# A change to a kernel

A Trainium2 kernel in raw Bass. Each change is traced through the code before it is run; then its result is given, and at the end why.

## The inputs

From the reference program:

~~~python
kernel_name = 'mk_adaln_attn_ffn_d1_seqx_r4_091a1c'
~~~

The reference program's inputs, by name, type and shape:

~~~text
x: float32 [32, 64, 1024]
itok_B_8_3872: int32 [32]
itok_B_0_15: int32 [32]
L0_cond_log_dt: float32 [64]
L0_cond_C: float32 [64, 64, 2]
L0_cond_log_A_real: float32 [64, 64]
L0_cond_A_imag: float32 [64, 64]
L0_cond_D: float32 [64]
L0_attn_Wq: float32 [1024, 1024]
L0_attn_Wk: float32 [256, 1024]
L0_attn_Wv: float32 [256, 1024]
L0_attn_Wo: float32 [1024, 1024]
L0_cond2_weights: float32 [16, 64, 64]
L0_ffn_W_base: float32 [1024, 1024]
L0_ffn_gate_W: float32 [8, 1024]
L0_ffn_A: float32 [8, 8, 1024]
L0_ffn_B: float32 [8, 1024, 8]
~~~

## The kernel

This version passes the check below. Parts that the changes do not touch are left out, as marked.

~~~python
from contextlib import ExitStack
import concourse.bass as bass
import numpy as np
from concourse import mybir
F32 = mybir.dt.float32
F32R = mybir.dt.float32r
I32 = mybir.dt.int32
U32 = mybir.dt.uint32
ALU = mybir.AluOpType
ACT = mybir.ActivationFunctionType
AX_X = mybir.AxisListType.X
P = 128
NB, S, L = 32, 64, 1024
TOK = NB * S
NJ = L // P
NMODE = 64
HD, NKV, REP = 32, 8, 4
# ... lines 18 to 21 left out
NPROJ = NE + NE * RANK
NBASE = NPROJ + L
# ... lines 24 to 26 left out
HB = 32
HGRP = 8
NHG = S // HGRP
HALF = P // 2
GP = HGRP // 2
KROW = P - 1 + L
ROUND = 12582912.0
# ... lines 34 to 48 left out
NCONST = _layout(("ident", P), ("cos", S), ("sin", S), ("causal", S), ("pos", NJ), ("step", HB),
                 ("off", 3), ("off_rad", 3), ("half_pi", 1), ("chan", 1), ("iota8", NE))
def constants():
# ... lines 52 to 56 left out
    put("ident", np.eye(P))
# ... lines 58 to 66 left out
    put("step", np.arange(HB)[None, :])
    im = (p >= NMODE)[:, None]
    off = np.concatenate([np.where(im, 0.5, 0.25), np.where(im, 0.25, 0.0), np.where(im, 0.0, 0.25)], axis=1)
    put("off", off)
    put("off_rad", off * SIN_SCALE)
# ... lines 72 to 75 left out
def across(ap, n):
    return ap.unsqueeze(1).to_broadcast([ap.shape[0], n, ap.shape[1]])
def along(ap, n):
    return ap.unsqueeze(2).to_broadcast([ap.shape[0], ap.shape[1], n])
def build(nc, x_conv, x_nat, lens, cond, modes, d_skip,
          w_qk, w_v, w_o, w_cond, w_ffn, w_b, consts, out):
    ctx = ExitStack()
    with ctx:
        def sb(name, shape, dt=F32, stack=ctx):
            return stack.enter_context(nc.sbuf_tensor(name, shape, dt))
        def signal(name):
            return ctx.enter_context(nc.semaphore(name))
        def signals(name, ring):
            return [signal(f"{name}{i}") for i in range(ring)]
        kpad = nc.dram_tensor("kpad", [S, KROW + 1], F32, kind="Internal")
# ... lines 91 to 93 left out
        x1_dram = nc.dram_tensor("x1_scratch", [TOK, L], F32, kind="Internal").ap()
        ps = ctx.enter_context(nc.psum_tensor("ps", [P, 8, 512], F32))
        cst = sb("cst", [P, NCONST])
        def C(name):
            at, n = CONSTS[name]
            return cst[:, at:at + n]
        s12 = ExitStack()
        y = [sb(f"y_{n}", [P, NJ, NB, S], F32R, s12) for n in ("hi", "lo")]
        WR = 3
        W_FIRST = 6
        wraw = sb("wraw", [P, WR, NJ * P], F32, s12)
        wsp = [sb(f"w12_{n}", [P, WR, NJ * P], F32R, s12) for n in ("hi", "lo")]
        s1 = ExitStack()
        TR = 3
        toep = sb("toep", [P, TR, L + HALF], F32, s1)
        XH, XR = 2, 2
        xc = sb("xc", [P, XR, 2, XH, NJ * NB], F32, s1)
# ... lines 111 to 116 left out
        d_at = sb("d_at", [P, NHG, 2], F32, s1)
        zeros = ym[0:S, 0, 0, 0:P - 1]
        GC = HGRP * HB
        ph = sb("ph", [P, 2, GC], F32, s1)
        mg = sb("mg", [P, 2, GC], F32, s1)
        rn = sb("rn", [P, 3, GC], F32, s1)
        ltab, rtab = ph[:, 0, :], ph[:, 1, :]
        ksb = sb("ksb", [P, 2, 2, GP * HB], F32, s1)
        s1.close()
        s2 = ExitStack()
        RR = 2
        rot = sb("rot", [P, RR, 512], F32, s2)
        rc = sb("rc", [P, RR, 512], F32, s2)
        SR = 3
        rf = sb("rf", [P, SR, 512], F32, s2)
        q_0 = sb("q_0", [P, 2, NQT, S], F32, s2)
        kc = sb("kc", [P, 2, NG, P], F32, s2)
        VR = 4
        vc = sb("vc", [P, VR, 4, 4, HD], F32, s2)
        CR = 3
        sc = sb("sc", [P, CR, 1024], F32, s2)
        stat = sb("stat", [P, CR, 3, 16], F32, s2)
        causal = sb("causal", [P, REP, S], F32, s2)
# ... lines 140 to 145 stand in the diff
            n = upto - sum(used.get(stack, []))
            take(stack, name, [P, n])
        def take(stack, name, shape, dt=F32):
            used.setdefault(stack, []).append(int(np.prod(shape[1:])))
            return sb(name, shape, dt, stack)
        Y_END = 2 * NJ * NB * S
        W_PART = WR * NJ * P
        ROPE_AT = Y_END + 3 * W_PART
        Q_AT = ROPE_AT + (2 * RR + SR) * 512
        QTOK = TOK // 4
        y_cols = [p[:].rearrange("p j b s -> p j (b s)") for p in y]
        def wo(part, t):
            return y_cols[part][:, 2 * (t % 4):2 * (t % 4) + 2, t // 4 * QTOK:(t // 4 + 1) * QTOK]
        over = ExitStack()
        take(over, "y_hi_again", [P, Y_END // 2])
# ... lines 161 to 164 left out
        def ot(part, i):
            return y_cols[part][:, 2 * (i % 2):2 * (i % 2) + 2, 2 * QTOK:3 * QTOK]
        s3 = ExitStack()
        def spare(name, part, j, shape):
            fill(s3, f"before_{name}", (part * NJ + j) * 4 * QTOK + 2 * QTOK)
            return take(s3, name, shape)
        xr = [spare(f"xr_{n}", 0, 4 + n, [P, L]) for n in range(3)]
        craw = spare("craw", 0, 7, [P, NPAIR, S])
        pr = spare("pr", 1, 4, [P, 2, 512])
        x1_first = spare("x1_0", 1, 5, [P, L])
# ... lines 175 to 183 left out
        x1_late = [take(s4, f"x1_{n}", [P, L]) for n in (2, 3)]
# ... lines 185 to 189 left out
        bexp_hi = take(s4, "bexp_hi", [2 * NH, L], F32R)
        bexp_lo = take(s4, "bexp_lo", [2 * NH, L], F32R)
        bexp_raw = take(s4, "bexp_raw", [2 * NH, L])
# ... lines 193 to 201 left out
        x1 = [x1_first, take(s4, "x1_1", [P, L])] + x1_late
# ... lines 203 to 213 left out
        s5.close()
        ld_cst, ld_prm, ld_len, ld_d = signal("ld_cst"), signal("ld_prm"), signal("ld_len"), signal("ld_d")
        ld_cond, ld_cmix = signal("ld_cond"), signal("ld_cmix")
        st_zero, st_first, st_k = signal("st_zero"), signals("st_first", GP), signals("st_k", 2 * XH)
        ld_near, ld_mid = signal("ld_near"), signal("ld_mid")
        ld_toep, ld_xc = signals("ld_toep", TR), signals("ld_xc", XR)
        ld_w = signals("ld_w", WR)
        st_stg = signals("st_stg", SR)
        ld_w3, ld_q, ld_k = signals("ld_w3", NQT), signals("ld_q", 2), signals("ld_k", 2)
        ld_v, ld_x = signals("ld_v", VR), signals("ld_x", 3)
        st_x1, st_last = signals("st_x1", 3), signal("st_last")
        ld_w4, ld_p4 = signals("ld_w4", NJ), signal("ld_p4")
        ld_x1, st_out = signals("ld_x1", 4), signals("st_out", 4)
        a_set, v_set, v_rho, v_ang, v_cs = [signal(n) for n in (
            "a_set", "v_set", "v_rho", "v_ang", "v_cs")]
# ... lines 229 to 234 stand in the diff
            "pe_k", "v_kl", "v_ke", "v_k")]
        pe_conv, v_mask, a_yhi, g_ylo = [signal(n) for n in (
            "pe_conv", "v_mask", "a_yhi", "g_ylo")]
        a_whi, g_wlo, pe_unit = [signal(n) for n in (
            "a_whi", "g_wlo", "pe_unit")]
        pe_v, v_v = signal("pe_v"), signal("v_v")
        pe_m, v_rot, v_rcos, g_rsin, g_rsum = [signal(n) for n in (
            "pe_m", "v_rot", "v_rcos", "g_rsin", "g_rsum")]
        a_w3, v_w3, g_w3 = [signal(n) for n in (
            "a_w3", "v_w3", "g_w3")]
        pe_s, v_sc, v_max, g_sub, a_exp, v_sum, v_rec, g_prob = [signal(n) for n in (
            "pe_s", "v_sc", "v_max", "g_sub", "a_exp", "v_sum", "v_rec", "g_prob")]
        v_pt, pe_o, a_othi, v_otlo, pe_y, a_pr, g_x1 = [signal(n) for n in (
            "v_pt", "pe_o", "a_othi", "v_otlo", "pe_y", "a_pr", "g_x1")]
        a_p4, g_p4, a_w4, v_w4 = [signal(n) for n in (
            "a_p4", "g_p4", "a_w4", "v_w4")]
        pe_mix, a_xfhi, v_xflo = [signal(n) for n in (
            "pe_mix", "a_xfhi", "v_xflo")]
        pe_f, v_gate, a_gate, v_h, pe_ht, a_hthi, v_htlo, pe_out, v_out = [signal(n) for n in (
            "pe_f", "v_gate", "a_gate", "v_h", "pe_ht", "a_hthi", "v_htlo", "pe_out", "v_out")]
        v_causal = signal("v_causal")
        v_wts, v_base = signal("v_wts"), signal("v_base")
        def bank(n):
            return ps[:, n, :]
# ... lines 259 to 261 left out
        def M(name):
            return t64[:, names64.index(name), :]
        LOGDT, LOGA, AIM, CRE, CIM = (prm[:, i, :] for i in range(5))
        def load_parameters(sp):
            for half in (slice(0, NMODE), slice(NMODE, P)):
                sp.dma_start(prm[half, :, :], modes).then_inc(ld_prm, 16)
            sp.dma_start(cst[:], consts).then_inc(ld_cst, 16)
            sp.wait_ge(g_zero, 2)
            sp.dma_start(kpad.ap()[:, 0:P - 1], zeros).then_inc(st_zero, 16)
            skip = d_skip.rearrange("(a g u k) -> k a g u", a=1, u=2, k=GP)
            for k in range(GP):
                sp.dma_start(d_at[k * HB:k * HB + 1, :, :], skip[k], allow_slow_non_contiguous=True).then_inc(ld_d, 16)
            sp.dma_start(len_i[:], lens.partition_broadcast(P)).then_inc(ld_len, 16)
            load_x_conv(sp, 0)
        def decay_rates(act):
# ... lines 277 to 281 left out
            act.activation(M("tanh"), M("rho"), ACT.Tanh, scale=0.5).then_inc(a_set, 1)
            act.activation(M("den"), M("ar"), ACT.Square).then_inc(a_set, 1)
            act.activation(M("aim2"), AIM, ACT.Square).then_inc(a_set, 1)
        def magnitudes(act, g):
            for i in range(2):
                act.wait_ge(g_mag, 2 * g + i + 1)
                act.activation(mg[:, i, :], mg[:, i, :], ACT.Exp).then_inc(a_mag, 1)
        def step_of(g):
            return g + 1
        def step_heads(step):
            return slice(step * GP, (step + 1) * GP) if step < 2 else slice((step - 1) * HGRP, step * HGRP)
        def step_cols(step):
            return slice(step * P, (step + 1) * P) if step < 2 else slice(0, GC)
        def sines(act, step):
            act.wait_ge(v_round, 3 * (step + 1))
            part = step_cols(step)
            for i in range(3):
                act.activation(rn[:, i, part], rn[:, i, part], ACT.Sin, scale=-SIN_SCALE,
                                          bias=C("off_rad")[:, i:i + 1]).then_inc(a_sin, 1)
        def first_magnitudes_and_sines(act):
            magnitudes(act, 0)
            act.wait_ge(v_ang, 1)
            act.wait_ge(ld_cst, 16)
            act.activation(M("sh"), M("r"), ACT.Sin, scale=0.5).then_inc(a_set, 1)
            act.activation(M("ch"), M("r"), ACT.Sin, scale=0.4999998, bias=C("half_pi")).then_inc(a_set, 1)
# ... lines 307 to 312 stand in the diff
                gp.wait_ge(g_rtab, 2)
            hs = slice(g * HGRP, (g + 1) * HGRP)
            for i, r in enumerate(("rho32", "rho")):
                gp.tensor_tensor(mg[:, i, :].rearrange("p (h s) -> p h s", s=HB), along(M(r)[:, hs], HB),
                                            across(C("step"), HGRP), ALU.mult).then_inc(g_mag, 1)
        def first_exponents(gp):
            gp.memset(zeros, 0.0).then_inc(g_zero, 1)
            gp.memset(d_at[:], 0.0).then_inc(g_zero, 1)
            gp.wait_ge(ld_cst, 16)
# ... lines 322 to 332 stand in the diff
            gp.wait_ge(g_set, link.n)
        link.n = 0
        def first_factors(gp):
            gp.wait_ge(a_set, 6)
            gp.tensor_tensor(M("den"), M("den"), M("aim2"), ALU.add).then_inc(g_den, 1)
            gp.tensor_tensor(M("em"), M("e1"), M("tanh"), ALU.mult)
            gp.tensor_tensor(M("u"), AIM, CRE, ALU.mult)
            gp.tensor_tensor(M("ua"), M("ar"), CIM, ALU.mult)
            link(gp, gp.tensor_tensor(M("w"), AIM, CIM, ALU.mult))
            gp.tensor_tensor(M("em"), M("em"), M("tanh"), ALU.add)
            link(gp, gp.tensor_tensor(M("u"), M("u"), M("ua"), ALU.add))
            gp.tensor_tensor(M("tanh"), M("e1"), M("e1"), ALU.add)
            link(gp, gp.tensor_tensor(M("ua"), M("ar"), CRE, ALU.mult))
            link(gp, gp.tensor_tensor(M("w"), M("w"), M("ua"), ALU.subtract))
            gp.wait_ge(a_set, 9)
            gp.tensor_tensor(M("sh2"), M("sh2"), M("e1"), ALU.mult)
# ... lines 349 to 354 left out
            if chain.n > 0:
                v.wait_ge(v_set, chain.n)
        chain.n = 0
        def phase_rates(v):
            v.wait_ge(a_set, 2)
            chain(v, v.scalar_tensor_tensor(M("rho"), M("ar"), -1.0, M("dt"), ALU.mult, ALU.mult))
            v.tensor_scalar(M("rho32"), M("rho"), float(HB), None, ALU.mult).then_inc(v_rho, 1)
            chain(v, v.tensor_tensor(M("th"), AIM, M("dt"), ALU.mult))
            chain(v, v.tensor_scalar(M("k"), M("th"), 1.0 / TWO_PI, ROUND, ALU.mult, ALU.add))
            chain(v, v.tensor_scalar(M("k"), M("k"), ROUND, None, ALU.subtract))
            chain(v, v.scalar_tensor_tensor(M("t0"), M("k"), -PI_A, M("th"), ALU.mult, ALU.add))
            chain(v, v.scalar_tensor_tensor(M("t1"), M("k"), -PI_B, M("t0"), ALU.mult, ALU.add))
            chain(v, v.scalar_tensor_tensor(M("r"), M("k"), -PI_C, M("t1"), ALU.mult, ALU.add))
            chain(v, v.tensor_scalar(M("vr"), M("r"), 1.0 / TWO_PI, None, ALU.mult))
            chain(v, v.tensor_scalar(M("t0"), M("vr"), float(HB), ROUND, ALU.mult, ALU.add))
# ... lines 370 to 386 stand in the diff
        def phases(v, step):
            phase_turns(v, step)
            phase_fractions(v, step)
        def first_tables(v):
            v.wait_ge(ld_cst, 16)
            phases(v, 0)
            v.wait_ge(g_den, 1)
            chain(v, v.reciprocal(M("den"), M("den")))
            v.wait_ge(g_set, 4)
            v.scalar_tensor_tensor(M("u"), M("u"), 2.0, M("den"), ALU.mult, ALU.mult)
            chain(v, v.scalar_tensor_tensor(M("w"), M("w"), 2.0, M("den"), ALU.mult, ALU.mult))
            v.wait_ge(g_fac, 1)
            v.tensor_tensor(M("t0"), M("sh"), M("u"), ALU.mult)
            v.tensor_tensor(M("t1"), M("em"), M("w"), ALU.mult)
            v.tensor_tensor(M("th"), M("sh"), M("w"), ALU.mult)
            chain(v, v.tensor_tensor(M("k"), M("em"), M("u"), ALU.mult))
            v.tensor_tensor(M("cr"), M("t0"), M("t1"), ALU.add)
            chain(v, v.tensor_tensor(M("ci"), M("th"), M("k"), ALU.subtract))
        def tables(v, step):
            part, hs = step_cols(step), step_heads(step)
            for i, c in enumerate(("cr", "ci")):
                v.wait_ge(a_sin, 3 * step + i + 1)
                w = rn[:, i, part].rearrange("p (h s) -> p h s", s=HB)
                chain(v, v.tensor_tensor(w, w, along(M(c)[:, hs], HB), ALU.mult))
            chain(v, v.tensor_tensor(rn[:, 0, part], rn[:, 0, part], rn[:, 1, part], ALU.subtract))
            v.wait_ge(a_mag, 2 if step < 2 else 2 * step)
            if step >= 2:
                v.wait_ge(pe_k, step)
            v.tensor_tensor(ltab[:, part], rn[:, 0, part], mg[:, 0, part], ALU.mult).then_inc(v_tab, 1)
# ... lines 416 to 443 stand in the diff
                    rows = slice(r * HALF, (r + 1) * HALF)
                    mm = pe.matmul(ps[:, 6 + r, cols], ltab[rows, cols], rtab[rows, cols], start=True, stop=True)
            mm.then_inc(pe_k, 1)
        def stored_before(g):
            return 16 * 2 * ((g + 1) // 2)
        def kernels_out(v, g):
            v.wait_ge(pe_k, step_of(g) + 1)
            if g == 2:
                for pair in range(GP):
                    v.wait_ge(st_first[pair], 16 * 2)
            if g > 2:
                for pair in range(XH):
                    v.wait_ge(st_k[g % 2 * XH + pair], stored_before(g - 2))
            k = ksb[:, g % 2, :, :]
            low = ps[:, 6, 0:GC].rearrange("p (u b) -> p u b", u=2)
            high = ps[:, 7, 0:GC].rearrange("p (u b) -> p u b", u=2)
# ... lines 460 to 466 stand in the diff
            eng.wait_ge(v_k, step_of(g) + 1)
            heads = kpad.ap()[g * HGRP:(g + 1) * HGRP, P - 1:P - 1 + L].rearrange("(u k) (a b) -> k a u b", u=2, b=HB)
            for pair in range(XH):
                for k in (pair, XH + pair):
                    eng.dma_start(heads[k], ksb[k * HB:(k + 1) * HB, g % 2, :, k * HB:(k + 1) * HB])\
                       .then_inc(st_k[g % 2 * XH + pair], 16)
        def kernels_stored(eng, n):
            g = n // GP
            if g == 0:
                eng.wait_ge(st_first[n], 16 * 2)
            else:
                eng.wait_ge(st_k[g % 2 * XH + n % XH], stored_before(g))
        def head(n, r):
            return n // XH * 2 * XH + r * XH + n % XH
        def load_x_conv(sp, t):
            if t >= XR:
                sp.wait_ge(pe_conv, (t - XR + 1) * XH)
            halves = x_conv.rearrange("(c q) h n -> q c h n", c=2)
            for r in range(2):
                first = head(t * XH, r)
                sp.dma_start(xc[r * HALF:(r + 1) * HALF, t % XR, :, :, :], halves[:, :, first:first + XH, :]).then_inc(ld_xc[t % XR], 16)
        FIRST_ROWS = [(0, 2 * P + HALF), (2 * P + HALF, NJ // 2 * P + HALF), (NJ // 2 * P + HALF, L + HALF)]
        ROW_HALVES = [(0, (L + HALF) // 2), ((L + HALF) // 2, L + HALF)]
# ... lines 490 to 493 left out
        def load_rows(eng, n, r, lo, hi, landed):
            eng.dma_start(toep[r * HALF:(r + 1) * HALF, n % TR, lo:hi],
                          bass.AP(kpad, head(n, r) * (KROW + 1) + lo, [[1, HALF], [1, hi - lo]])).then_inc(landed, 16)
        def load_first_toeplitz(eng, r):
            eng.wait_ge(st_zero, 16)
            kernels_stored(eng, 0)
            for (lo, hi), landed in zip(FIRST_ROWS, (ld_near, ld_mid, ld_toep[0])):
                load_rows(eng, 0, r, lo, hi, landed)
        def load_second_toeplitz(eng):
            kernels_stored(eng, 1)
            for r in range(2):
                load_rows(eng, 1, r, 0, L + HALF, ld_toep[1])
        def load_toeplitz(sp, n):
            if n - TR + 1 > 0:
                sp.wait_ge(pe_conv, n - TR + 1)
            for r in range(2):
                for lo, hi in ROW_HALVES:
                    load_rows(sp, n, r, lo, hi, ld_toep[n % TR])
        W_PIECES = 4
        W_COLS = NJ * P // W_PIECES
# ... lines 514 to 522 stand in the diff
                    load_x_conv(sp, t)
                kernels_stored(sp, n)
                load_toeplitz(sp, n)
                part, piece = divmod(n - W_FIRST + 1, W_PIECES)
                if 0 <= part < 3:
                    cols = slice(piece * W_COLS, (piece + 1) * W_COLS)
                    source = w_v[:, part * NJ * P:(part + 1) * NJ * P] if part < 2 else w_qk[0]
                    sp.dma_start(wraw[:, part, cols], source[:, cols]).then_inc(ld_w[part // 2 * 2], 16)
        def wide(pe, n, c, d, start, stop=False):
            at = d * P + (1 - c) * HALF
            for r in range(2):
                rows = slice(r * HALF, (r + 1) * HALF)
                mm = pe.matmul(ps[:, 2 * (n % 3) + r, d * NB:NJ * NB], toep[rows, n % TR, at:at + P],
                               xc[rows, n // XH % XR, 1 - c, n % XH, 0:(NJ - d) * NB],
                               start=start, stop=stop)
            return mm
        def narrow(pe, n, c, d, start, stop=False):
            for half in range(2):
                at = d * P + (1 + half - c) * HALF
                for r in range(2):
                    rows = slice(r * HALF, (r + 1) * HALF)
                    mm = pe.matmul(ps[half * HALF:(half + 1) * HALF, 2 * (n % 3) + r, d * NB:NJ * NB], toep[rows, n % TR, at:at + HALF],
                                   xc[rows, n // XH % XR, 1 - c, n % XH, 0:(NJ - d) * NB],
# ... lines 546 to 549 left out
        def convolve(pe, n):
            t = n // XH
# ... lines 552 to 560 left out
                    if n == 0 and (d, c) == (2, 0):
                        pe.wait_ge(ld_mid, 16 * 2)
                    if n == 0 and (d, c) == (4, 0):
                        pe.wait_ge(ld_toep[0], 16 * 2)
                    mm = wide(pe, n, c, d, start=((d, c) == WIDE[0]))
                for d, c in NARROW:
                    mm = narrow(pe, n, c, d, start=False, stop=((d, c) == NARROW[-1]))
            else:
                for d, c in [WIDE[0]] + NARROW:
                    mm = narrow(pe, n, c, d, start=((d, c) == WIDE[0]))
                for d, c in WIDE[1:]:
                    if n == 1 and (d, c) == WIDE[5]:
                        kernels_pe(pe, 1)
                    mm = wide(pe, n, c, d, start=False, stop=((d, c) == WIDE[-1]))
            mm.then_inc(pe_conv, 1)
        def keep_busy(pe, times, n):
# ... lines 577 to 586 stand in the diff
            keep_busy(pe, 1, 2 * P)
            for n in range(S // 2):
                convolve(pe, n)
                if n % GP == 3 and n // GP + 2 < NHG:
# ... lines 591 to 598 stand in the diff
            v.tensor_copy(len_f[:], len_i[:]).then_inc(v_len, 1)
            v.wait_ge(v_len, 1)
            v.tensor_tensor(valid[:], across(len_f[:], NJ), along(C("pos"), NB), ALU.is_gt).then_inc(v_valid, 1)
            v.wait_ge(v_valid, 1)
            tables(v, 1)
# ... lines 604 to 609 stand in the diff
                    kernels_out(v, g + 1)
                if k == 2 and g + 2 < NHG:
                    tables(v, step_of(g + 2))
                v.wait_ge(pe_conv, n + 1)
                if n - 1 > 0:
                    v.wait_ge(a_yhi, n - 1)
                if n - 1 > 0:
                    v.wait_ge(g_ylo, n - 1)
                pair = ps[:, 2 * (n % 3):2 * (n % 3) + 2, 0:NJ * NB]
                v.tensor_tensor(ym[:, n % 2, :, :], pair,
                                across(valid[:].rearrange("p j b -> p (j b)"), 2), ALU.mult).then_inc(v_mask, 1)
                if n == 0:
                    kernels_out(v, 1)
                if k == 0 and g + 2 < NHG:
                    phases(v, step_of(g + 2))
        def y_pair(part, n, i):
            return y[part][:, :, :, head(n, i)]
# ... lines 627 to 632 stand in the diff
            magnitudes(act, 1)
            sines(act, step_of(1))
            for n in range(S // 2):
                g = n // GP
                if n % GP == 1 and g + 2 < NHG:
                    magnitudes(act, g + 2)
                    sines(act, step_of(g + 2))
                if n % GP == 0 and 0 < g < NHG - 1:
                    store_kernels(act, g + 1)
                if n == W_FIRST + 9:
                    weight_hi(act, -1)
                if n == W_FIRST + 13:
                    weight_hi(act, 0)
                act.wait_ge(v_mask, n + 1)
                act.activation(y_pair(0, n, 0), ym_pair(n, 0), ACT.Copy)
                act.activation(y_pair(0, n, 1), ym_pair(n, 1), ACT.Copy).then_inc(a_yhi, 1)
                if n == 0:
                    store_kernels(act, 1)
        def conv_lo(gp):
            exponents(gp, 1)
            for n in range(S // 2):
                g = n // GP
                if n % GP == 0 and g + 2 < NHG:
# ... lines 656 to 666 left out
        def w_slot(m):
            return slice(0, 2) if m < 0 else slice((m + 2) % WR, (m + 2) % WR + 1)
        def w_loaded(eng, m):
            s = w_slot(m).start
            pieces = (2 * W_PIECES, 0, W_PIECES)[s]
            whole = 0 if m <= 0 else (m - 1) // WR + 1 if s == 0 else m // WR + (s == 1)
            eng.wait_ge(ld_w[s], 16 * (pieces + whole))
        def w_users(m):
            return 0 if m <= 0 else 1 if m < WR else m - WR + 2
        def load_weights(sp, m):
# ... lines 677 to 681 left out
            sp.dma_start(wraw[:, s, :], w_qk[m]).then_inc(ld_w[s], 16)
        def weight_hi(act, m):
# ... lines 684 to 686 left out
            act.activation(wsp[0][:, w_slot(m), :], wraw[:, w_slot(m), :], ACT.Copy).then_inc(a_whi, 1)
        def value_weight_lo(gp, part):
            gp.wait_ge(a_whi, 1)
            return gp.tensor_tensor(wsp[1][:, part, :], wraw[:, part, :], wsp[0][:, part, :].bitcast(F32), ALU.subtract)
        def weight_lo(gp, m):
            gp.wait_ge(a_whi, m + 2)
            gp.tensor_tensor(wsp[1][:, w_slot(m), :], wraw[:, w_slot(m), :],
# ... lines 694 to 705 left out
        def tile_done(eng, n):
            m, g = ORDER[n]
            if g < 3:
                eng.wait_ge(pe_m, sum(other < 3 for _, other in ORDER[:n + 1]))
            else:
                eng.wait_ge(pe_unit, m + 2)
        def stores_up_to(n):
            return 16 * (n // SR + 1)
        def stored(eng, n):
            eng.wait_ge(st_stg[n % SR], stores_up_to(n))
        def qkv_transfers(sp):
# ... lines 717 to 722 left out
            for i, (m, g) in enumerate(ORDER):
                n = NVB + i
                if i % 4 == 0 and i // 4 + WR < NU:
                    load_weights(sp, i // 4 + WR)
# ... lines 727 to 746 left out
                sp.wait_ge(g_rsum, i + 1)
                src = rf[:, n % SR, :]
                if m < NG:
                    sp.dma_start(k_dram[m, :, g * 512:(g + 1) * 512], src).then_inc(st_stg[n % SR], 16)
                else:
                    sp.dma_start(q_dram[8 * g:8 * g + 8, :, m - NG, :].rearrange("b p s -> p b s"), src.rearrange("p (b s) -> p b s", s=S)).then_inc(st_stg[n % SR], 16)
                if (m, g) == (Z, 0):
                    for last in range(n - SR + 1, n + 1):
                        stored(sp, last)
                    load_q(sp, 0)
                    for t in range(4):
                        load_w3(sp, t)
                    load_q(sp, 1)
            for n in range(NVB + 4 * NU - SR, NVB + 4 * NU):
                stored(sp, n)
        def qkv_matmuls(pe):
            yt = [p.rearrange("p j b s -> p j (b s)") for p in (y[0][:], y[1][:])]
            wv = [w[:, 0:2, :].rearrange("p a n -> p (a n)").rearrange("p (j d) -> p j d", j=NJ) for w in wsp]
            pe.wait_ge(v_ke, NHG + 1)
            pe.wait_ge(a_whi, 1)
            pe.wait_ge(g_wlo, 1)
            def value_tile(h, b0, b1, s0, s1):
                out = ps[:, h, :].rearrange("p (b s) -> p b s", s=S)[:, 0:b1 - b0, s0:s1]
                out = out if b0 == 0 else bank(h + NG * (b0 // 8))
                for j in range(NJ):
                    for a, b in PASSES:
                        mm = pe.matmul(out, wv[a][:, j, h * P:(h + 1) * P], y[b][:, j, b0:b1, s0:s1],
                                       start=(j == 0 and a + b == 0), stop=(j == NJ - 1 and a == 1))
                return mm
            pe.wait_ge(v_mask, S // 2 - 1)
            pe.wait_ge(a_yhi, S // 4)
            pe.wait_ge(g_ylo, S // 4)
            for h in range(NG):
                value_tile(h, 0, 8, 0, S // 2)
            pe.wait_ge(v_mask, S // 2)
            pe.wait_ge(a_yhi, S // 2)
            pe.wait_ge(g_ylo, S // 2)
# ... lines 784 to 810 left out
        def v_ready(eng, n):
            if n < NVB - 1:
                eng.wait_ge(pe_v, n + 1)
            else:
                eng.wait_ge(pe_unit, 1)
        def staging_free(eng, n):
            if n >= SR:
                stored(eng, n - SR)
# ... lines 819 to 835 left out
        def qkv_rope(v):
            swap = [(i + HD // 2) % HD for i in range(HD)]
            v.wait_ge(g_ylo, S // 2)
            v.tensor_copy(causal[:], across(C("causal"), REP)).then_inc(v_causal, 1)
# ... lines 840 to 843 left out
            for n in range(4 * NU):
                m, g = ORDER[n]
                lead = n - LEAD
                if lead == 0:
                    v.wait_ge(v_causal, 1)
                    scale(v, 0)
                    maximum(v, 0)
                    wo_lo(v, 0)
                if lead == 1:
                    scale(v, 1)
                    maximum(v, 1)
                    sums(v, 0)
                if lead == 2:
                    scale(v, 2)
# ... lines 858 to 863 left out
                if lead == 4:
                    scale(v, 3)
# ... lines 866 to 873 left out
                if lead == 6:
                    scale(v, 4)
# ... lines 876 to 882 left out
                v.tensor_tensor(rc[:, n % RR, :].rearrange("p (b s) -> p b s", s=S),
                                            acc.rearrange("p (b s) -> p b s", s=S), across(C("cos"), 8), ALU.mult).then_inc(v_rcos, 1)
            wo_lo(v, 6)
        def qkv_rope_sin(gp):
            for n in range(4 * NU):
# ... lines 888 to 910 left out
                gp.tensor_tensor(r, r, across(C("sin"), 8), ALU.mult).then_inc(g_rsin, 1)
# ... lines 912 to 914 left out
                gp.tensor_tensor(rf[:, (NVB + n) % SR, :], rot[:, n % RR, :], rc[:, n % RR, :], ALU.add).then_inc(g_rsum, 1)
# ... lines 916 to 921 left out
        def wo_split(eng, t):
            eng.wait_ge(a_w3, t + 1)
            if sum(n not in WO_GP for n in range(t + 1)) > 0:
                eng.wait_ge(v_w3, sum(n not in WO_GP for n in range(t + 1)))
            if sum(n in WO_GP for n in range(t + 1)) > 0:
                eng.wait_ge(g_w3, sum(n in WO_GP for n in range(t + 1)))
        def wo_hi(act, t):
            act.wait_ge(ld_w3[t], 16)
            act.activation(wo(0, t), wo_raw(t), ACT.Copy).then_inc(a_w3, 1)
        def wo_lo(eng, t):
            eng.wait_ge(a_w3, t + 1)
            ins = eng.tensor_tensor(wo(1, t), wo_raw(t), wo(0, t).bitcast(F32), ALU.subtract)
            ins.then_inc(g_w3 if t in WO_GP else v_w3, 1)
        def load_kv(sp, i):
# ... lines 936 to 940 left out
            for quad in range(4):
                G = quad // 2
                keys = v_dram[G, :, i * P:(i + 1) * P].rearrange("(g k) c -> k g c", g=4)
                sp.dma_start(vc[quad * HB:(quad + 1) * HB, i % VR, :, :, :].rearrange("p g a d -> p g (a d)"),
# ... lines 945 to 986 left out
        def scores(pe, u):
# ... lines 988 to 994 left out
            for rep in range(REP):
                for G in range(NG):
                    for g in range(4):
                        rows = slice(g * HD, (g + 1) * HD)
                        mm = pe.matmul(ps[G * S:(G + 1) * S, g, rep * S:(rep + 1) * S], q_sb[i % 2][rows, b, G * REP + rep, :],
                                       kc[rows, i % 2, G, b * S:(b + 1) * S], start=True, stop=True)
            mm.then_inc(pe_s, 1)
        def values(pe, u):
# ... lines 1003 to 1010 left out
            for j in range(2):
                for g in range(4):
                    for quad in range(4):
# ... lines 1014 to 1016 left out
                        rows = slice(quad * HB, (quad + 1) * HB)
                        mm = pe.matmul(ps[g * HD:(g + 1) * HD, quad, 256:384], vc[rows, i % VR, g, 2 * b + j, :],
                                       probs[rows, g, :, j, :], start=(j == 0), stop=(j == late))
# ... lines 1020 to 1024 left out
        def o_banks(G):
            return ps[:, 2 * G:2 * G + 2, 256:384].rearrange("p h (r q) -> p h r q", q=HB)
        def o_heads(part, u, G):
            b = u % 2
            return ot(part, u // 2)[:, G, :].rearrange("p (r h q) -> p h r q", r=REP, h=4)[:, 2 * b:2 * b + 2, :, :]
        def o_hi(act, u):
# ... lines 1031 to 1034 left out
            act.activation(o_heads(0, u, 0), o_banks(0), ACT.Copy)
            act.activation(o_heads(0, u, 1), o_banks(1), ACT.Copy).then_inc(a_othi, 1)
# ... lines 1037 to 1040 left out
        def project(pe, i, n):
# ... lines 1042 to 1048 left out
            for at in range(3 * NQT):
# ... lines 1050 to 1052 left out
                heads = ot(a, i)[:, t // REP, t % REP * P:(t % REP + 1) * P]
                mm = pe.matmul(ps[:, 6 + n, :], heads, wo(c, t)[:, n, :],
# ... lines 1055 to 1066 left out
        def scale(v, u):
            v.wait_ge(pe_s, u + 1)
            v.scalar_tensor_tensor(sc[:, u % CR, :].rearrange("p (g k) -> p g k", g=4), ps[:, 0:4, 0:256], INV_SQRT,
                                   across(causal[:].rearrange("p r k -> p (r k)"), 4), ALU.mult, ALU.add).then_inc(v_sc, 1)
# ... lines 1071 to 1073 left out
        def subtract_max(gp, u):
            gp.wait_ge(v_max, u + 1)
            gp.tensor_tensor(sc_groups(u), sc_groups(u), along(stat[:, u % CR, 0, :], S), ALU.subtract).then_inc(g_sub, 1)
# ... lines 1077 to 1079 left out
        def sums(v, u):
            v.wait_ge(a_exp, u + 1)
            v.tensor_reduce(stat[:, u % CR, 1, :], sc_groups(u), AX_X, ALU.add).then_inc(v_sum, 1)
            v.wait_ge(v_sum, u + 1)
            v.reciprocal(stat[:, u % CR, 2, :], stat[:, u % CR, 1, :]).then_inc(v_rec, 1)
        def normalise(gp, u):
            gp.wait_ge(v_rec, u + 1)
            gp.tensor_tensor(sc_groups(u), sc_groups(u), along(stat[:, u % CR, 2, :], S), ALU.mult).then_inc(g_prob, 1)
# ... lines 1088 to 1092 left out
        def attention_softmax(v):
            for w in STEPS:
                if w == 4:
                    v.wait_ge(ld_cond, 16)
                    for b in range(2):
                        r = slice(b * S, (b + 1) * S)
                        v.tensor_scalar(cidx[r, :], cidx_i[r, b::2], float(S), C("chan")[r, :],
                                                    ALU.mult, ALU.add).then_inc(v_cidx, 1)
                if w + CR < NUNIT:
                    scale(v, w + CR)
# ... lines 1103 to 1114 left out
        def add_residual(gp, i, n):
# ... lines 1116 to 1118 left out
            gp.tensor_tensor(x, pr[:, n, :], x, ALU.add).then_inc(g_x1, 1)
# ... lines 1120 to 1134 left out
        def take_projection(act, i, n):
# ... lines 1136 to 1138 left out
            act.activation(pr[:, n, :], bank(6 + n), ACT.Copy).then_inc(a_pr, 1)
# ... lines 1140 to 1158 left out
        def w4_place(t, part):
            return part if t < WB_EARLY else 1 - part
        W4_HALVES = (slice(0, NBASE // 2), slice(NBASE // 2, NBASE))
        def load_w4(sp, t, halves=W4_HALVES):
            for cols in halves:
                sp.dma_start(wb_raw[t][:, w4_place(t, 1), cols], w_ffn[:, t, cols]).then_inc(ld_w4[t], 16)
        def ffn_transfers(sp):
            sp.wait_ge(pe_y, 2 * NPAIR)
            for half in range(2):
                sp.dma_start(bexp_raw[half * NH:(half + 1) * NH, :], w_b).then_inc(ld_p4, 16)
# ... lines 1169 to 1175 left out
            for done, piece in enumerate(LAST_SMALL):
                lo, hi = JOINT[piece]
                sp.wait_ge(v_out, 3 * (NPAIR - 1) + done + 1)
                cols = slice(max(lo - NPROJ, 0), hi - NPROJ)
                sp.dma_start(out[(NPAIR - 1) * P:, cols], x1[(NPAIR - 1) % 4][:, cols]).then_inc(st_last, 16)
# ... lines 1181 to 1183 left out
        def mix_channels(pe, i):
# ... lines 1185 to 1192 left out
            for t in range(NJ):
                for half in range(2):
                    for b in range(2):
                        rows, at = slice(b * S, (b + 1) * S), t * P + half * HALF
                        mm = pe.matmul(ps[half * HALF:(half + 1) * HALF, b, t * S:(t + 1) * S],
                                       x1[i % 4][rows, at:at + HALF], craw[rows, i, :], start=True, stop=True)
            mm.then_inc(pe_mix, 1)
        def joint_bank(i, piece):
            return ps[:, 2 + 3 * (i % 2) + piece, :]
# ... lines 1202 to 1204 left out
        def joint(pe, i, half, pieces=(0, 1, 2), blocks=None):
            if half == 0:
# ... lines 1207 to 1212 left out
            for t in blocks or range(half * 4, half * 4 + 4):
# ... lines 1214 to 1224 left out
        def turn_h(pe, i):
            pe.wait_ge(v_h, i + 1)
            pe.wait_ge(v_base, i + 1)
            pe.transpose(turned_h(i), hw[:].rearrange("p a n -> p (a n)"), C("ident")).then_inc(pe_ht, 1)
# ... lines 1229 to 1259 left out
        def xf_batch(i, part, b):
            return xf[i % 2][:, part, :, b * S:(b + 1) * S]
        def mixed(b):
            return bank(b).rearrange("p (t d) -> p t d", d=S)
        def xf_hi(act, i):
# ... lines 1265 to 1267 left out
            for b in range(2):
                act.activation(xf_batch(i, 0, b), mixed(b), ACT.Copy).then_inc(a_xfhi, 1)
        def w4_hi(act, t):
            act.wait_ge(ld_w4[t], 16 * 2)
            act.activation(wb[t][:, w4_place(t, 0), :], wb_raw[t][:, w4_place(t, 1), :], ACT.Copy).then_inc(a_w4, 1)
# ... lines 1273 to 1276 left out
        def ffn_hi(act):
# ... lines 1278 to 1281 left out
            act.activation(bexp_hi[:], bexp_raw[:], ACT.Copy).then_inc(a_p4, 1)
            for i in range(NPAIR + 1):
                if i >= 1:
# ... lines 1285 to 1291 left out
                    act.activation(ht[:], turned_h(i - 1), ACT.Copy).then_inc(a_hthi, 1)
# ... lines 1293 to 1298 left out
        def gate(v, i):
# ... lines 1300 to 1306 left out
            v.tensor_tensor(x, joint_bank(i, 0)[:, NPROJ:JOINT[0][1]], x, ALU.add).then_inc(v_base, 1)
# ... lines 1308 to 1315 left out
            link(8, v.tensor_tensor(gs[:, 4:5], gt[:, 2, 0:1], gt[:, 2, 1:2], ALU.add))
            v.reciprocal(gs[:, 5:6], gs[:, 4:5]).then_inc(v_gate, 1)
            for k in range(2):
                ins = v.tensor_scalar(gt[:, 4 + k, :], C("iota8"), gt[:, 3, k:k + 1], gt[:, 2, k:k + 1],
# ... lines 1320 to 1322 left out
            link(11, v.tensor_tensor(gt[:, 6, :], gt[:, 4, :], gt[:, 5, :], ALU.add))
# ... lines 1324 to 1327 left out
            for copy in range(2):
                ins = v.tensor_tensor(hw[:, copy, :].rearrange("p (e r) -> p e r", r=RANK),
                                      joint_bank(i, 0)[:, NE:NPROJ].rearrange("p (e r) -> p e r", r=RANK),
                                      along(gt[:, 7, :], RANK), ALU.mult)
# ... lines 1332 to 1352 left out
        def add_experts(v, i):
            v.wait_ge(v_base, i + 1)
            for done, piece in enumerate(LAST_SMALL):
                lo, hi = JOINT[piece]
                v.wait_ge(pe_out, 3 * i + done + 1)
                x = x1[i % 4][:, max(lo - NPROJ, 0):hi - NPROJ]
                total = joint_bank(i, piece)[:, 0:hi - lo] if piece else own_experts(i)
                v.tensor_tensor(x, total, x, ALU.add).then_inc(v_out, 1)
# ... lines 1361 to 1397 left out
def _layouts(i):
    def head_rows(w, heads):
        return w.reshape(-1, HD, L)[heads].reshape(-1, L)
# ... lines 1401 to 1405 left out
    wo = i["L0_attn_Wo"].reshape(L, -1, HD)[:, q_heads].reshape(L, NQT, P)
    ffn = np.concatenate([i["L0_ffn_gate_W"], i["L0_ffn_A"].reshape(NE * RANK, L), i["L0_ffn_W_base"]])
    return [
        x.reshape(NB, S, NJ, P)[..., ::-1].transpose(3, 1, 2, 0).reshape(P, S, NJ * NB),
        x.reshape(TOK, L),
# ... lines 1411 to 1419 left out
        i["L0_ffn_B"].transpose(0, 2, 1).reshape(NE * RANK, L),
        constants(),
    ]
def kernel(**inputs):
# ... lines 1424 to 1431 left out
    out = nc.dram_tensor("out_dram", (TOK, L), F32, kind="ExternalOutput").ap()
    build(nc, *args, out)
    r = run_bass_kernel_spmd(nc, [arrays], core_ids=[0])
    return r.results[0]["out_dram"].reshape(NB, S, L)
~~~

## The check

Each version is built for the chip and then run in the instruction-level simulator with its race detector on. The run must end, and the outputs must be finite and agree with the reference within bounds. A version can fail by a data race, a semaphore race, a deadlock, NaN or inf, wrong values, a read of memory that it has not written, or a refusal by the build. The simulator fills memory that was never written with NaN and refuses most reads of bytes that still belong to an earlier tile. The race detector takes semaphore waits and drains, with what follows from them, as order. Queue order serves between TensorE's matmuls and transposes, except in the row-tile case below; on another engine it does not order a compute instruction's write after an earlier compute instruction's read, whatever the distance. It also counts as data races, when nothing orders them, two engines on one PSUM bank and 32-partition quadrant, reads included; two matmuls from different row tiles of one tiling mode into one bank and quadrant; and two Pool instructions in which different Q7 cores both read or both write the same 16 partitions, the cores being counted from each operand's start partition. A wait on an engine's compute instruction covers its earlier compute instructions. Most reads of SBUF or PSUM bytes last written under another tensor's name are refused, padding included.

## Change 1, to the kernel above

~~~diff
--- before.py
+++ after.py
@@ -140,6 +140,7 @@
         cidx_i = sb("cidx_i", [P, NB], I32, s2)
         cidx = sb("cidx", [P, NPAIR], U32, s2)
         s2.close()
+        skip_at = wraw[:, WR - 1, 0:2 * P].rearrange("p (h n) -> p h n", h=2)
         s12.close()
         used = {}
         def fill(stack, name, upto):
@@ -229,6 +230,7 @@
         g_zero, v_cidx, v_len, v_valid = [signal(n) for n in (
             "g_zero", "v_cidx", "v_len", "v_valid")]
         g_set, g_den, g_fac, g_rtab = [signal(n) for n in ("g_set", "g_den", "g_fac", "g_rtab")]
+        a_skip, g_ph = signal("a_skip"), signal("g_ph")
         g_mag, a_mag, v_ph, v_round, a_sin, v_tab = [signal(n) for n in (
             "g_mag", "a_mag", "v_ph", "v_round", "a_sin", "v_tab")]
         pe_k, v_kl, v_ke, v_k = [signal(n) for n in (
@@ -307,6 +309,9 @@
             act.wait_ge(a_set, 7)
             act.activation(M("sh2"), M("sh"), ACT.Square, scale=float(np.sqrt(2.0))).then_inc(a_set, 1)
             sines(act, 0)
+            act.wait_ge(ld_d, 16 * GP)
+            for half in range(2):
+                act.activation(skip_at[:, half, :], C("ident"), ACT.Copy, scale=d_at[:, 0, half:half + 1]).then_inc(a_skip, 1)
         def exponents(gp, g):
             if g > 0:
                 gp.wait_ge(v_tab, 2 * g)
@@ -322,11 +327,17 @@
             gp.wait_ge(v_rho, 1)
             exponents(gp, 0)
             first_factors(gp)
+            gp.wait_ge(v_ang, 1)
+            turns(gp, 1, g_ph)
             gp.wait_ge(a_mag, 2)
-            for step in range(2):
-                gp.wait_ge(a_sin, 3 * (step + 1))
-                part = step_cols(step)
-                gp.tensor_tensor(rtab[:, part], rn[:, 2, part], mg[:, 1, part], ALU.mult).then_inc(g_rtab, 1)
+            first_right_tables(gp, 0)
+            gp.wait_ge(g_ph, 2)
+            whole_turns(gp, 1, g_ph)
+            first_right_tables(gp, 1)
+        def first_right_tables(gp, step):
+            gp.wait_ge(a_sin, 3 * (step + 1))
+            part = step_cols(step)
+            gp.tensor_tensor(rtab[:, part], rn[:, 2, part], mg[:, 1, part], ALU.mult).then_inc(g_rtab, 1)
         def link(gp, ins):
             ins.then_inc(g_set, 1)
             link.n += 1
@@ -370,17 +381,27 @@
             chain(v, v.tensor_scalar(M("t1"), M("t0"), ROUND, None, ALU.subtract))
             v.scalar_tensor_tensor(M("v32"), M("vr"), float(HB), M("t1"), ALU.mult, ALU.subtract).then_inc(v_ang, 1)
             v.wait_ge(v_ang, 1)
-        def phase_turns(v, step):
+        def turns(eng, step, done):
             part = step_cols(step)
             for i, r in enumerate(("v32", "vr")):
-                v.tensor_tensor(ph[:, i, part].rearrange("p (h s) -> p h s", s=HB), along(M(r)[:, step_heads(step)], HB),
-                                across(C("step"), (part.stop - part.start) // HB), ALU.mult).then_inc(v_ph, 1)
-            v.wait_ge(v_ph, 5 * step + 2)
+                eng.tensor_tensor(ph[:, i, part].rearrange("p (h s) -> p h s", s=HB), along(M(r)[:, step_heads(step)], HB),
+                                  across(C("step"), (part.stop - part.start) // HB), ALU.mult).then_inc(done, 1)
+        def whole_turns(eng, step, done):
+            part = step_cols(step)
             for i, half in enumerate((0, 0, 1)):
-                v.tensor_scalar(rn[:, i, part], ph[:, half, part], C("off")[:, i:i + 1], ROUND, ALU.add, ALU.add).then_inc(v_ph, 1)
+                eng.tensor_scalar(rn[:, i, part], ph[:, half, part], C("off")[:, i:i + 1], ROUND, ALU.add, ALU.add).then_inc(done, 1)
+        def turned_before(step):
+            return 5 * (step - 1) if step > 1 else 0
+        def phase_turns(v, step):
+            turns(v, step, v_ph)
+            v.wait_ge(v_ph, turned_before(step) + 2)
+            whole_turns(v, step, v_ph)
         def phase_fractions(v, step):
             part = step_cols(step)
-            v.wait_ge(v_ph, 5 * step + 5)
+            if step == 1:
+                v.wait_ge(g_ph, 5)
+            else:
+                v.wait_ge(v_ph, turned_before(step) + 5)
             for i, half in enumerate((0, 0, 1)):
                 v.scalar_tensor_tensor(rn[:, i, part], rn[:, i, part], ROUND, ph[:, half, part],
                                        ALU.subtract, ALU.subtract).then_inc(v_round, 1)
@@ -416,28 +437,29 @@
             if step >= 2:
                 v.wait_ge(a_sin, 3 * step + 3)
                 v.tensor_tensor(rtab, rn[:, 2, :], mg[:, 1, :], ALU.mult).then_inc(v_tab, 1)
+        def skips_pe(pe, half):
+            pe.wait_ge(a_skip, half + 1)
+            pe.matmul(ps[:, 6 + half, step_cols(half)], skip_at[:, half, :], C("ident"), start=True, stop=False)
         def first_kernels_pe(pe, half):
             pe.wait_ge(v_tab, half + 1)
             pe.wait_ge(g_rtab, half + 1)
             cols = step_cols(half)
-            pe.matmul(ps[:, 6, cols], ltab[:, cols], rtab[:, cols], start=True, stop=True).then_inc(pe_k, 1)
+            pe.matmul(ps[:, 6 + half, cols], ltab[:, cols], rtab[:, cols], start=False, stop=True).then_inc(pe_k, 1)
         def first_kernels_out(v, half):
             v.wait_ge(pe_k, half + 1)
-            k = ksb[:, 0, half:half + 1, :]
-            v.tensor_copy(k, ps[:, 6, step_cols(half)].unsqueeze(1)).then_inc(v_ke, 1)
-            v.wait_ge(v_ke, half + 1)
-            k0 = k.rearrange("p u (i b) -> p u i b", b=HB)[:, :, :, 0]
-            v.tensor_tensor(k0, k0, along(d_at[:, 0, half:half + 1], GP), ALU.add).then_inc(v_k, 1)
-        def store_first_kernels(eng, half):
+            v.tensor_copy(ksb[:, 0, half:half + 1, :], ps[:, 6 + half, step_cols(half)].unsqueeze(1)).then_inc(v_k, 1)
+        def store_first_kernels(eng, half, heads):
             eng.wait_ge(v_k, half + 1)
-            heads = kpad.ap()[half * GP:(half + 1) * GP, P - 1:P - 1 + L].rearrange("k (a b) -> k a b", b=HB)
-            for pair in range(XH):
-                for k in (pair, XH + pair):
-                    eng.dma_start(heads[k], ksb[k * HB:(k + 1) * HB, 0, half, k * HB:(k + 1) * HB])\
-                       .then_inc(st_first[half * XH + pair], 16)
+            rows = kpad.ap()[half * GP:(half + 1) * GP, P - 1:P - 1 + L].rearrange("k (a b) -> k a b", b=HB)
+            for k in heads:
+                eng.dma_start(rows[k], ksb[k * HB:(k + 1) * HB, 0, half, k * HB:(k + 1) * HB])\
+                   .then_inc(st_first[half * XH + k % XH], 16)
         def kernels_pe(pe, g):
             pe.wait_ge(v_tab, 2 * (g + 1))
-            pe.wait_ge(v_ke, step_of(g))
+            if g == 1:
+                pe.wait_ge(v_k, 2)
+            else:
+                pe.wait_ge(v_ke, g - 1)
             for u in range(2):
                 cols = slice(u * P, (u + 1) * P)
                 for r in range(2):
@@ -460,7 +482,7 @@
             v.tensor_copy(k, low).then_inc(v_kl, 1)
             v.wait_ge(v_kl, g)
             v.tensor_tensor(k, k, high, ALU.add).then_inc(v_ke, 1)
-            v.wait_ge(v_ke, step_of(g) + 1)
+            v.wait_ge(v_ke, g)
             k0 = k.rearrange("p u (i b) -> p u i b", b=HB)[:, :, :, 0]
             v.tensor_tensor(k0, k0, along(d_at[:, g, :], GP), ALU.add).then_inc(v_k, 1)
         def store_kernels(eng, g):
@@ -514,9 +536,9 @@
         def conv_loads(sp):
             for t in range(1, XR):
                 load_x_conv(sp, t)
-            store_first_kernels(sp, 0)
+            store_first_kernels(sp, 0, (0, 1, 3))
             load_first_toeplitz(sp, 0)
-            store_first_kernels(sp, 1)
+            store_first_kernels(sp, 1, (0, 2, 1, 3))
             for n in range(2, S // 2):
                 t = (n - TR + 1) // XH + XR - 1
                 if n - TR + 1 > 0 and (n - TR + 1) % XH == 0 and t < S // 2 // XH:
@@ -577,10 +599,15 @@
             for _ in range(times):
                 pe.matmul(ps[0:min(n, P), 5, 0:n], C("ident")[:, 0:min(n, P)], cst[:, 0:n], start=True, stop=True)
         def conv_matmuls(pe):
+            pe.wait_ge(ld_cst, 16)
+            pe.wait_ge(v_round, 3)
+            keep_busy(pe, 3, 2 * P)
+            skips_pe(pe, 0)
+            skips_pe(pe, 1)
+            keep_busy(pe, 2, HB)
             first_kernels_pe(pe, 0)
-            pe.wait_ge(ld_cst, 16)
-            keep_busy(pe, 2, 2 * P)
-            keep_busy(pe, 22, HB)
+            keep_busy(pe, 1, 2 * P)
+            keep_busy(pe, 16, HB)
             first_kernels_pe(pe, 1)
             keep_busy(pe, 12, HB)
             kernels_stored(pe, 0)
@@ -591,8 +618,6 @@
                     kernels_pe(pe, n // GP + 2)
         def conv_masks(v):
             tables(v, 0)
-            phase_turns(v, 1)
-            v.wait_ge(ld_d, 16 * GP)
             first_kernels_out(v, 0)
             phase_fractions(v, 1)
             v.wait_ge(ld_len, 16)
@@ -604,6 +629,7 @@
             first_kernels_out(v, 1)
             phases(v, step_of(1))
             tables(v, step_of(1))
+            v.wait_ge(ld_d, 16 * GP)
             for n in range(S // 2):
                 g, k = n // GP, n % GP
                 if k == 0 and 0 < g < NHG - 1:
@@ -627,6 +653,7 @@
         def ym_pair(n, i):
             return ym[:, n % 2, i, :].rearrange("p (j b) -> p j b", b=NB)
         def conv_hi(act):
+            store_first_kernels(act, 0, (2,))
             sines(act, 1)
             load_first_toeplitz(act, 1)
             load_second_toeplitz(act)
~~~

### Trace

1. The hunks, in order.
 - `skip_at` is a view of `wraw` slot 2, columns 0:256, as [P, 2, 128].
 - New semaphores `a_skip` and `g_ph`.
 - ScalarE, after `sines(act, 0)`, waits `ld_d` 64 and writes both halves of `skip_at`.
 - Pool takes step 1's phase turns: `ph` and `rn`, columns 128:256, counted on `g_ph`.
 - The phase code splits into `turns` and `whole_turns`, with `turned_before` for `v_ph`.
 - `skips_pe` opens groups in banks 6 and 7. `first_kernels_pe` closes them with `start=False`.
 - `first_kernels_out` becomes one copy that increments `v_k`; its `v_ke` increment goes.
 - `store_first_kernels` takes a head list. `kernels_pe` and `kernels_out` get new `v_ke` counts.
 - SP stores heads (0, 1, 3) of half 0, and all of half 1.
 - PE warm-up is reordered. VectorE loses `phase_turns(v, 1)` and its `ld_d` wait moves later.
 - ScalarE stores head 2 of half 0.

2. Does `skip_at` collide with weights in `wraw`? The first DMA into slot 2 is at `part` = 2, that is n - 5 = 8, n = 13. By then SP has passed `sp.wait_ge(pe_conv, n - TR + 1)` with value 11 in `load_toeplitz` for n = 13. The PE skip matmuls precede every convolution on PE, and they waited on `a_skip`, so the ScalarE writes are ordered as well. Writer and reader both use the name `wraw`. Closed by the `pe_conv` wait.

3. Are the sources of `skip_at` ready? `d_at` is zeroed by Pool, then four row DMAs follow `g_zero` 2, each adding 16; `act.wait_ge(ld_d, 16 * GP)` is 64, the full total. `C("ident")` is covered by ScalarE's earlier `ld_cst` wait. A [P, 1] scale is a legal ScalarE pointer operand.

4. Is the value the same? `skip_at` is diag(d_at[p]), and lhsT.T @ ident gives d at (p, p). `d_at` is nonzero only at partition k*32, so d lands at row k*32, column k*32. The store takes rows and columns k*32:(k+1)*32, so that is element (0, 0) of each block, where the old add put it. The old copies in other blocks were never stored. Equal.

5. Does accumulation survive? Half 0 uses bank 6 columns 0:128, half 1 bank 7 columns 128:256. Each group starts in its own bank. `keep_busy` between them writes bank 5, and the Trainium skill's PSUM page says that a start flag clears only the bank it writes (and its quadrants). Bits in banks 6 and 7 stay set, so the `start=False` matmuls add. VectorE reads bank 6 after `pe_k` 1 while PE goes on in banks 5 and 7; no shared bank. `kernels_pe(1)` writes banks 6 and 7 only after `v_k` 2, when both copies are done. Holds.

6. Pool's step 1. `turns(gp, 1, g_ph)` waits `v_ang` 1, which follows `vr` and `v32`; it writes columns 128:256, disjoint from step 0's columns. `gp.wait_ge(g_ph, 2)` precedes `whole_turns`, which adds 3 for a total of 5. VectorE waits `g_ph` 5 before `phase_fractions(v, 1)`. `v_round` then reaches 6, which `sines(act, 1)` awaits. Pool's `rtab` write over `ph[:, 1, 128:256]` waits `a_sin` 6, after those fractions read it. All operands are SBUF, legal for Pool, and all partitions match, so each Q7 core stays on its own 16.

7. `v_ph` counts: step 0 makes 5; step 2 waits 5 + 2 and 5 + 5, from `turned_before(2)` = 5. Step 7 waits from 5 * 6 = 30, after steps 0, 2..6. Agrees. Step 2's overwrite of `ph` comes after `first_kernels_out(v, 1)`, whose `pe_k` 2 follows `g_rtab` 2 and `v_tab` 2.

8. Stores. `st_first[0]` gets k = 0 from SP and k = 2 from ScalarE; `st_first[1]` gets k = 1, 3; half 1 fills indices 2 and 3. Each reaches 32, and each wait is for 32, the total. No partial sum is waited on.

9. Early deadlock? ScalarE blocks on `v_k` 1 before `sines(act, 1)`. That needs `pe_k` 1, which needs `a_skip` 2, `v_tab` 1 and `g_rtab` 1; those need only step 0 sines and `ld_d`. VectorE runs `first_kernels_out(v, 0)` before `phase_fractions(v, 1)`, so no cycle arises.

10. `v_ke` after the change. The increment in `first_kernels_out` is gone, which removed two. What remains is one in `kernels_out(g)`: `v.tensor_tensor(k, k, high, ALU.add).then_inc(v_ke, 1)`. It runs for g = 1 at n = 0, then for `g + 1` with 0 < g < NHG - 1. NHG = 64 // 8 = 8, so those are 2..7. Total 7. Local waits: `kernels_out(1)` waits 1, `kernels_out(7)` waits 7; `kernels_pe(2)` waits 1, `kernels_pe(7)` waits 6. These agree.

11. Are there other waits on `v_ke`? `qkv_matmuls` has `pe.wait_ge(v_ke, NHG + 1)`, that is 9, and no hunk touches it. Before the change the total was 2 + 7 = 9, exactly this constant, so no unseen increment made up the count. After the change the maximum is 7.

12. Following it: PE finishes the convolutions, enters `qkv_matmuls` and stops at a wait for 9 with the semaphore at 7. VectorE has no further `kernels_out` to issue. `pe_v` and `pe_m` never rise, so the rope, the attention and the outputs behind PE never proceed.

13. Weighing: the new buffer, the accumulation groups, the Pool phases and the split stores all check out, and no race or illegal operand appears ahead of this point. The missed `v_ke` total in `qkv_matmuls` is certain on every schedule. The forecast is a hang at PE's wait for `v_ke` 9, after the convolution stage.

Verdict before the run: it deadlocks (chance of passing: 3 in 100).

### Result

The version deadlocked.

~~~text
DeadlockException: Deadlock detected!
simulate(): machine quiescent with 11 timeline(s) still parked — deadlock:
  Core 0: PE is stuck at I-5723 (EventSemaphore, just before kernel.py:800): v_ke (Sem191) is 7 and must be >= 9. Everything found on this core that adds to it has run; DVE I-2649 (TensorTensor, kernel.py:484) is the last in program order.
  Core 0: PL is stuck at I-953 (TensorTensor, kernel.py:720): a_whi (Sem197) is 2 and must be >= 3. ACT I-1741 (Activation, kernel.py:714) would add 1, but ACT is stuck at it; 8 more instructions would add to it.
  Core 0: ACT is stuck at I-1741 (Activation, kernel.py:714): pe_unit (Sem199) is 0 and must be >= 1. PE I-5968 (Matmult, kernel.py:800) would add 1, but comes 243 instructions after I-5723, where PE is stuck; 10 more instructions would add to it.
  Core 0: SP is stuck at I-320 (DMACopy, kernel.py:749): v_v (Sem201) is 0 and must be >= 1. DVE I-2687 (StreamTranspose, kernel.py:870) would add 1, but DVE is stuck at it; 7 more instructions would add to it.
  Core 0: DVE is stuck at I-2687 (StreamTra
~~~

## Trying a fix

Steps 10 to 12 found this: the message's PE line has `v_ke` at 7 against 9, the stale `NHG + 1` in `qkv_matmuls`. The repair must ask for the seven increments left, `NHG - 1`; the other printed `v_ke` waits already agree.

~~~diff
--- before.py
+++ after.py
@@ -790,5 +790,5 @@
             yt = [p.rearrange("p j b s -> p j (b s)") for p in (y[0][:], y[1][:])]
             wv = [w[:, 0:2, :].rearrange("p a n -> p (a n)").rearrange("p (j d) -> p j d", j=NJ) for w in wsp]
-            pe.wait_ge(v_ke, NHG + 1)
+            pe.wait_ge(v_ke, NHG - 1)
             pe.wait_ge(a_whi, 1)
             pe.wait_ge(g_wlo, 1)
~~~

The seventh `v_ke` increment is on the last `kernels_out` addition, which reads bank 7 and follows the bank 6 copy, so the wait at 7 still orders PE's value tiles behind every kernel read, and it is reached. The patch adds no new order or space. The remaining risk is a fault in the later stages that the deadlock hid, but the change leaves their printed lines alone. A pass is likely. Chance of passing: 92 in 100.

The patched version passed the check.

The pass shows that a wait for seven is met; the patched version was not run on a chip. The patch cures the fault and adds no order beyond the change's own. The try's "must ask for the seven increments" is too strong: removing the wait would serve, since `pe.wait_ge(v_mask, S // 2 - 1)`, also ahead of the value tiles, follows the last `kernels_out` in VectorE's program and covers its reads.

## Why change 1 failed

The deciding rule comes from the code: a wait above the sum of all increments never passes. Before the change, the two increments in `first_kernels_out` and the seven in `kernels_out` together made the nine that `qkv_matmuls` asks for. A chip would hang too, since the debugging page of the Trainium skill names unsatisfiable semaphore waits as a cause of kernel hangs.

The trace in hindsight. The trace's forecast was right. Steps 10 and 11 decided it, and step 12 placed the stop where the message does. Step 11's total rests on the printed lines, since a match with the constant alone does not exclude an increment in the left-out ones; the message bears it out, with `v_ke` at 7 and everything found that adds to it already run.

Step 9's "only step 0 sines and `ld_d`" is too narrow: `v_tab` 1 and `g_rtab` 1 also wait for `a_mag` 2, and `v_tab` 1 for Pool's first factors. Its conclusion stands: the message has `a_whi` at 2, and the first two `weight_hi` calls, in `conv_hi`, come after ScalarE's wait for `v_k` 1.



The patched version differs from the failing one only in this wait, so its pass settles for the checker the doubts closed in steps 2 to 9 about `skip_at`, the accumulation groups, `g_ph` and the split stores.

To carry over. When a change removes increments of a semaphore, recount its new total against every wait on that semaphore in the whole kernel, including later stages that the diff does not touch.
